# A change to a kernel

A Trainium2 kernel in Tile. Each change is traced through the code before it is run; then its result is given, and at the end why.

## The inputs

From the reference program:

~~~python
kernel_name = 'mk_macaron_d1_jaxref_r8_a7ddfe'
_drawn_inputs = setup_inputs
def setup_inputs(seed: int=0):
    np.random.seed(seed)
    _w = jnp.asarray
    def _L0_attn_setup():
        import jax, jax.numpy as jnp
        import numpy as np
        H = 32
        DN = 128
        DR = 64
        DV = 128
        DQ = DN + DR
        HID = 512
        NEG_INF = -1e+30
        key = jax.random.key(seed)
        k0, k1, k2, k3 = jax.random.split(key, 4)
        B, S = (4, 128)
        hidden_states = jax.random.normal(k0, (B, S, HID), dtype=jnp.float32)
        wq = jax.random.normal(k1, (HID, H * DQ), dtype=jnp.float32) * 0.02
        wkv = jax.random.normal(k2, (HID, H * (DN + DV) + DR), dtype=jnp.float32) * 0.02
        wo = jax.random.normal(k3, (H * DV, HID), dtype=jnp.float32) * 0.02
        return {'hidden_states': hidden_states, 'wq': wq, 'wkv': wkv, 'wo': wo}
    _L0_attn_in = _L0_attn_setup()
    def _L0_ffn_setup():
        import jax, jax.numpy as jnp
        import numpy as np
        BATCH, SEQ, D = (2, 256, 512)
        K, TOPK, RANK = (64, 16, 16)
        ALPHA = 32.0
        SCALING = ALPHA / RANK
        key = jax.random.key(seed)
        k1, k2, k3, k4 = jax.random.split(key, 4)
        x = jax.random.normal(k1, (BATCH, SEQ, D), dtype=jnp.float32)
        A = jax.random.normal(k2, (K, RANK, D), dtype=jnp.float32) * 0.02
        B = jax.random.normal(k3, (K, D, RANK), dtype=jnp.float32) * 0.02
        Wr = jax.random.normal(k4, (K, D), dtype=jnp.float32) * 0.02
        return {'x': x, 'A': A, 'B': B, 'Wr': Wr}
    _L0_ffn_in = _L0_ffn_setup()
    _d = {'L0_attn_hidden_states': _L0_attn_in['hidden_states'], 'L0_attn_wq': _L0_attn_in['wq'], 'L0_attn_wkv': _L0_attn_in['wkv'], 'L0_attn_wo': _L0_attn_in['wo'], 'L0_ffn_A': _L0_ffn_in['A'], 'L0_ffn_B': _L0_ffn_in['B'], 'L0_ffn_Wr': _L0_ffn_in['Wr']}
    _x0 = _d['L0_attn_hidden_states']
    _d['L0_attn_hidden_states'] = jax.random.normal(jax.random.fold_in(jax.random.key(seed), 1), (4, 256, 512), dtype=_x0.dtype)
    del _x0
    return _d
def setup_inputs(seed=0):
    import zlib
    import numpy as np
    out = dict(_drawn_inputs(seed))
    spreads = {}
    factors = {'L0_attn_wq': 4.189, 'L0_ffn_A': 2.73, 'L0_ffn_Wr': 2.896}
    for name, (base, spread) in spreads.items():
        noise = np.random.default_rng([zlib.crc32(name.encode()), seed]).standard_normal(out[name].shape)
        drawn = base * np.exp(spread * noise) if base else spread * noise
        out[name] = jnp.asarray(drawn.astype(out[name].dtype))
    for name, factor in factors.items():
        out[name] = (out[name] * factor).astype(out[name].dtype)
    return out
~~~

## The kernel

This version passes the check below. Parts that the changes do not touch are left out, as marked.

~~~python
import heapq
from contextlib import ExitStack
import concourse.bass as bass
import concourse.tile as tile
from concourse import mybir
from concourse._compat import with_exitstack
from concourse.masks import make_identity
F32 = mybir.dt.float32
AF = mybir.ActivationFunctionType
ALU = mybir.AluOpType
AX = mybir.AxisListType
P = 128
B, S, D = 4, 256, 512
N = B * S
NT = N // P
DC = D // P
H, DN, DR, DV = 32, 128, 64, 128
DQ = DN + DR
HG = 2
NG = H // HG
E, R = 64, 16
KR = E * R
KC = KR // P
SCALE = DQ ** -0.5
EPS = 1e-5
MASKED = -1e30
TAKEN = -3e38
# ... lines 28 to 39 left out
):
    nc = tc.nc
    const = ctx.enter_context(tc.tile_pool(name="const", bufs=1))
    small = ctx.enter_context(tc.tile_pool(name="small", bufs=4))
    scratch = ctx.enter_context(
        tc.tile_pool(name="scratch", bufs=1, space=bass.MemoryType.DRAM)
    )
    turning = ctx.enter_context(
        tc.tile_pool(name="turning", bufs=3, space=bass.MemoryType.DRAM)
    )
    xscope = ctx.enter_context(ExitStack())
    xpool = xscope.enter_context(tc.tile_pool(name="xop", bufs=1))
    vpool = xscope.enter_context(tc.tile_pool(name="wv", bufs=1))
    ps_mm = ctx.enter_context(tc.tile_pool(name="ps_mm", bufs=5, space=bass.MemoryType.PSUM))
    ps_s = ctx.enter_context(tc.tile_pool(name="ps_s", bufs=1, space=bass.MemoryType.PSUM))
    ps_t = ctx.enter_context(tc.tile_pool(name="ps_t", bufs=2, space=bass.MemoryType.PSUM))
    x = const.tile([P, NT, D], F32, tag="x", name="x")
    def load_x(ts):
        for t in ts:
            nc.sync.dma_start(x[:, t, :], x_in[t * P : (t + 1) * P, :])
    load_x((0, 1))
    wr_sb = const.tile([P, DC, E], F32, tag="wr", name="wr_sb")
    nc.sync.dma_start(wr_sb, wr_t.rearrange("(c p) e -> p c e", p=P))
    ident = const.tile([P, P], F32, tag="ident", name="ident")
    make_identity(nc, ident)
    eps = const.tile([P, 1], F32, tag="eps", name="eps")
    nc.gpsimd.memset(eps, EPS)
    warm = const.tile([P, 1], F32, tag="warm", name="warm")
    nc.scalar.activation(warm, eps, AF.Sqrt)
    zeros = const.tile([P, P], F32, tag="zeros", name="zeros")
    nc.vector.memset(zeros, 0.0)
    idle = ps_s.tile([P, 512], F32, tag="s", name="idle")
    for _ in range(14):
        nc.tensor.matmul(idle[:, 0:P], lhsT=zeros, rhs=zeros, start=True, stop=True)
    def norm_stats(ts, name):
        n = len(ts)
        mv = small.tile([P, n, 2], F32, tag="mv", name=f"mv_{name}")
        for j, t in enumerate(ts):
            st = small.tile([P, nc.vector.BN_STATS_DIM], F32, tag="st", name=f"st_{name}_{t}")
            tc.keep_in_program_order(nc.vector.bn_stats(out=st, in_=x[:, t, :]))
            nc.vector.bn_aggr(out=mv[:, j, :], in_=st)
        std = small.tile([P, n], F32, tag="std", name=f"std_{name}")
        nc.scalar.activation(std, mv[:, :, 1], AF.Sqrt, bias=eps)
        minus = small.tile([P, n], F32, tag="minus", name=f"minus_{name}")
        nc.scalar.mul(minus, mv[:, :, 0], -1.0)
        rstd = small.tile([P, n], F32, tag="rstd", name=f"rstd_{name}")
        nc.vector.reciprocal(rstd, std)
        bias = small.tile([P, n], F32, tag="bias", name=f"bias_{name}")
# ... lines 88 to 90 left out
    def normed(pool, ts, name, made=None):
        made = made or [pool.tile([P, D], F32, tag="xn", name=f"xn_{name}_{t}") for t in ts]
        for t, xn, (rstd, bias) in zip(ts, made, norm_stats(ts, f"{name}_{ts[0]}")):
            nc.scalar.activation(xn, x[:, t, :], AF.Identity, bias=bias, scale=rstd)
        return made
    def turned_x(xn, name):
        pt = ps_t.tile([P, DC, P], F32, tag="pt", name=f"ptx_{name}")
        for c in range(DC):
            nc.tensor.transpose(pt[:, c, :], xn[:, c * P : (c + 1) * P], ident)
        return pt
    STEPS = (
# ... lines 102 to 109 left out
    STEPS_LATE = (
# ... lines 111 to 118 left out
    READS = (
        (0, 0, 0), (1, 1, 0), (0, 1, 0), (0, 1, 1), (1, 1, 1), (0, 0, 1), (1, 0, 0), (1, 1, 2)
    )
    LAST = (3, 4, 5, 6)
# ... lines 123 to 137 left out
    def right_sums(eng, t, b11, b12, b21, b22, late=None, pinned=False):
        right, pieces = right_pieces(t, b11, b12, b21, b22)
        late = late or eng
        for piece, on in zip(pieces, (eng, eng, late, late)):
            made = piece(on)
            if pinned:
                tc.keep_in_program_order(made)
                pinned = False
        return right
    def right_pieces(t, b11, b12, b21, b22):
        sums = ((b12, b12, b11), (t[0], b22, b12), (t[1], t[0], b11), (t[2], b21, t[0]))
        pieces = [lambda eng, of=of: eng.tensor_tensor(*of, ALU.subtract) for of in sums]
        return (
            {"M1": b11, "M2": b21, "M3": b22, "M4": t[2], "M5": b12, "M6": t[0], "M7": t[1]},
            pieces,
        )
    def seven(product, read, name, steps=STEPS):
        banks = {}
        for m, b, first, reads in steps:
            if first:
                banks[b] = ps_mm.tile([P, 512], F32, tag="mm", name=f"{name}_{b}")
            product(m, banks[b], first)
            for r in reads:
                read(r, banks[b])
            yield
    def take(steps, n):
        for _ in range(n):
            next(steps, None)
    A_AT = {"M5": 0, "M6": 1, "M7": 2, "M4": 3}
    A_GIVEN = {"M1": (0, 0), "M2": (1, 0), "M3": (1, 1)}
    kept_a = scratch.tile([P, 4, 2, 512], F32, tag="kept_a", name="kept_a")
    kept_b = scratch.tile([P, 4, 4, 256], F32, tag="kept_b", name="kept_b")
    a_v = a_t.rearrange("(c p) k -> p c k", p=P)
    b_v = b_t.rearrange("(c p) d -> p c d", p=P)
    def a_block(k, n):
        return slice(2 * k, 2 * k + 2), slice(512 * n, 512 * n + 512)
    def b_block(k, n):
        return slice(4 * k, 4 * k + 4), slice(256 * n, 256 * n + 256)
    def load_experts(scope, name, side, eng, between):
        pool = scope.enter_context(
            tc.tile_pool(name=f"{name}_w", bufs=1, side=side, reuse_waits="tile")
        )
        b_sb = pool.tile([P, KC, D], F32, tag="b", name=f"b_{name}")
        bt = pool.tile([P, 3, 4, 256], F32, tag="bt", name=f"bt_{name}")
        a_sb = pool.tile([P, DC, KR], F32, tag="a", name=f"a_{name}")
        at = pool.tile([P, 3, 2, 512], F32, tag="at", name=f"at_{name}")
# ... lines 184 to 195 left out
        def keep():
            nc.sync.dma_start(kept_a[:, 0], a_of[1])
            nc.sync.dma_start(kept_a[:, 1:4].rearrange("p t c k -> p (t c k)"), at.rearrange("p t c k -> p (t c k)"))
            nc.sync.dma_start(kept_b[:, 0], b_of[1])
            nc.sync.dma_start(kept_b[:, 1:4].rearrange("p t c d -> p (t c d)"), bt.rearrange("p t c d -> p (t c d)"))
# ... lines 201 to 205 left out
    def load_kept(pool, of, m):
        kept, view, block, shape = (
            (kept_a, a_v, a_block, [P, 2, 512]) if of == "a" else (kept_b, b_v, b_block, [P, 4, 256])
        )
        to = pool.tile(shape, F32, tag=f"{of}_{m}", name=f"{of}_f2_{m}", bufs=1)
        if m in A_GIVEN:
            c, e = block(*A_GIVEN[m])
            nc.sync.dma_start(to, view[:, c, e])
        else:
            nc.sync.dma_start(to, kept[:, A_AT[m]])
        return to
    def ffn(name, pairs, a_sums, b_sums, after, late, aside=None):
        with ExitStack() as scope:
            work = scope.enter_context(
                tc.tile_pool(name=f"{name}_work", bufs=2, side="right", reuse_waits="tile")
            )
            def gates(n, ps):
                sc = work.tile([P, E], F32, tag="sc", name=f"sc_{n}")
                nc.vector.tensor_copy(sc, ps[:, 0:E])
                top = work.tile([P, 8], F32, tag="top", name=f"top_{n}")
                nc.vector.max(out=top, in_=sc)
                left = work.tile([P, E], F32, tag="left", name=f"left_{n}")
# ... lines 228 to 230 left out
                top2 = work.tile([P, 8], F32, tag="top2", name=f"top2_{n}")
                nc.vector.max(out=top2, in_=left)
                left2 = work.tile([P, E], F32, tag="left2", name=f"left2_{n}")
# ... lines 234 to 236 left out
                nmax = work.tile([P, 1], F32, tag="nmax", name=f"nmax_{n}")
# ... lines 238 to 240 left out
                gate = work.tile([P, E], F32, tag="gate", name=f"gate_{n}", bufs=4)
                den = work.tile([P, 1], F32, tag="den", name=f"den_{n}")
# ... lines 243 to 245 left out
                rden = work.tile([P, 1], F32, tag="rden", name=f"rden_{n}")
# ... lines 247 to 249 left out
            def prepare(pair):
# ... lines 251 to 253 left out
                xt = work.tile([P, 2, DC, P], F32, tag="fxT", name=f"fxT_{n}")
# ... lines 255 to 257 left out
                xs = work.tile([P, 4, 2, P], F32, tag="fxs", name=f"fxs_{n}")
# ... lines 259 to 270 left out
                for i, t in enumerate(pair):
                    ps = ps_mm.tile([P, 512], F32, tag="mm", name=f"pr_{name}_{t}")
# ... lines 273 to 282 left out
            def hidden(pair, left, hgs):
                n = f"{name}_{pair[0]}"
                hg = hgs[pair] = work.tile([P, 2, KR], F32, tag="hg", name=f"hg_{n}")
                def product(m, ps, first):
                    for c in range(2):
                        nc.tensor.matmul(
                            ps,
                            lhsT=left[m][:, c, :],
                            rhs=a_right[m][:, c, :],
                            start=first and c == 0,
                            stop=c == 1,
                            skip_group_check=True,
                        )
                def read(r, ps):
                    i, j, adds = READS[r]
                    to = hg[:, i, j * 512 : (j + 1) * 512]
                    if adds == 1:
                        nc.vector.tensor_tensor(to, to, ps, ALU.add)
                    elif adds:
                        nc.vector.tensor_copy(to, ps)
                    else:
                        nc.scalar.copy(to, ps)
# ... lines 305 to 308 left out
            def gated(hg, gate, pinned):
                ek = E // 2
                for j in range(2):
                    for i in range(2):
                        to = hg[:, i, j * 512 : (j + 1) * 512].rearrange("p (e r) -> p e r", r=R)
                        of = gate[i][:, j * ek : (j + 1) * ek].unsqueeze(2)
                        made = nc.gpsimd.tensor_tensor(
                            to, to, of.to_broadcast([P, ek, R]), ALU.mult
                        )
                        if pinned:
                            tc.keep_in_program_order(made)
            def turned(pair, hg):
                n = f"{name}_{pair[0]}"
                hgT = work.tile([P, 2, KC, P], F32, tag="hgT", name=f"hgT_{n}")
                hs = work.tile([P, 3, 4, P], F32, tag="hs", name=f"hs_{n}", bufs=1)
                s1, s2, s4 = (hs[:, i] for i in range(3))
                a11, a12, a21, a22 = (hgT[:, i, j : j + 4] for i in range(2) for j in (0, 4))
                for i, j in ((0, 0), (1, 0), (1, 1), (0, 1)):
                    pool, tag = (ps_t, "pt") if i or j else (ps_s, "s")
                    pt = pool.tile([P, 4, P], F32, tag=tag, name=f"pth_{n}_{i}_{j}")
# ... lines 329 to 345 left out
                def product(m, ps, first):
                    for c in range(4):
                        nc.tensor.matmul(
                            ps[:, 0:256],
                            lhsT=left[m][:, c, :],
                            rhs=b_right[m][:, c, :],
                            start=first and c == 0,
                            stop=c == 3,
                            skip_group_check=True,
                        )
                def read(r, ps):
                    i, j, _ = READS[r]
                    to = x[:, pair[i], j * 256 : (j + 1) * 256]
                    nc.vector.tensor_tensor(to, to, ps[:, 0:256], ALU.add)
# ... lines 360 to 416 left out
    OUTER = {"M1": 0, "M2": 1, "M7": 2, "M4": 3, "M5": 4, "M3": 5, "M6": 6}
    INNER = {"M1": 0, "M2": 1, "M7": 2, "M4": 3, "M5": 4, "M6": 5, "M3": 6}
    xop = [xpool.tile([P, 7, S], F32, tag=f"x{o}", name=f"xop_{o}") for o in range(7)]
    early = [xop[o][:, 6] for o in (6, 5)]
    def inner_sums(o, eng, between=None):
        blocks = [xop[o][:, i] for i in range(4)]
        if o < 2:
            blocks[2] = early[o]
        left_sums(
            eng,
            [xop[o][:, i] for i in (4, 5, 6, 2)],
            *blocks,
            pinned=o > 1,
            between=between,
        )
    def last_outer():
        for of, i in ((early[1], 2), (xop[1][:, 3], 3)):
            tc.keep_in_program_order(
                nc.gpsimd.tensor_tensor(xop[5][:, i], of, xop[6][:, i], ALU.subtract)
            )
# ... lines 437 to 467 left out
    def right_sums_of(p):
        tiles = {}
        def load():
            w = tiles["w"] = opool.tile([P, HG, 512], F32, tag="w", name=f"wo_{p}", bufs=1)
            nc.sync.dma_start(w, wo_v[:, p * HG : (p + 1) * HG, :])
        def one(i):
            w = tiles["w"]
            if i == 0:
                tiles["t"] = opool.tile([P, 3, 256], F32, tag="t", name=f"to_{p}", bufs=1)
            t = [tiles["t"][:, k] for k in range(3)]
            b11, b12, b21, b22 = (
                w[:, k, n * 256 : (n + 1) * 256] for k in range(2) for n in range(2)
            )
            to, a, b = ((b12, b12, b11), (t[0], b22, b12), (t[1], t[0], b11), (t[2], b21, t[0]))[i]
            nc.gpsimd.tensor_tensor(to, a, b, ALU.subtract)
        def keep():
            to = kept_right[p // 4][:, p % 4]
            nc.sync.dma_start(to[:, 0], tiles["w"][:, 0, 256:512])
            nc.sync.dma_start(to[:, 1:4], tiles["t"])
        return load, [lambda i=i: one(i) for i in range(4)], keep
    def two_levels(pool, bufs, name, blocks):
        t, right = {}, {}
        at = {"M1": (0, 0), "M5": (0, 1), "M2": (1, 0), "M3": (1, 1)}
        inner = {"M1": 0, "M5": 1, "M2": 2, "M3": 3, "M6": 4, "M7": 5, "M4": 6}
        def made(m):
            t[m] = pool.tile([P, 7, P], F32, tag="w", name=f"{name}_{m}", bufs=bufs)
            right[m] = {n: t[m][:, i] for n, i in inner.items()}
            if m == "M1":
                right["M7"] = right["M1"]
            return t[m]
        def load(m):
            made(m)
            for i, view in enumerate(blocks(*at[m])):
                nc.sync.dma_start(t[m][:, i : i + 3 : 2], view)
        def less(to, a, b):
            return nc.gpsimd.tensor_tensor(to, a, b, ALU.subtract)
        def plain(m):
            return t[m][:, 0:4]
# ... lines 506 to 517 left out
    FIRST_SUMS = ("T", "M1", "M2", "M6o", "M6", "M5", "M3", "M4o")
    weights = {}
    def begin_qk(p):
        weights["qk", p] = two_levels(
            qkpool,
            7,
            f"wqk_{p}",
            lambda k, n: [view[:, 2 * k : 2 * k + 2, p * HG + n, 0:DN] for view in (wq_v, wk_v)],
        )
    def begin_v(k):
        weights["v", k] = two_levels(
            vpool,
            6,
            f"wv_{k}",
            lambda c, n: [wv_v[:, 2 * c : 2 * c + 2, (2 * k + n) * HG + j] for j in range(HG)],
        )
    def load_all(key):
        for m in ("M1", "M5", "M2", "M3"):
            weights[key][1](m)
    def sum_all(key, pinned=False):
        sums = weights[key][2]
        for name in FIRST_SUMS:
            for one in sums[name]:
                made = one()
                if pinned:
                    tc.keep_in_program_order(made)
                    pinned = False
# ... lines 545 to 560 left out
    def right_pool(scope, name):
        return scope.enter_context(
            tc.tile_pool(name=name, bufs=2, side="right", reuse_waits="tile")
        )
# ... lines 565 to 568 left out
    work = right_pool(attention, "work")
    pairs = right_pool(attention, "pairs")
    mask = pairs.tile([P, 3, P], F32, tag="mask", name="mask", bufs=1)
# ... lines 572 to 584 left out
    BLOCK = ((0, 3), (1, 2))
    def chain(*parts):
        for part in parts:
            yield from part
    def make_qk(p):
# ... lines 590 to 592 left out
        dst = qks[p] = pairs.tile([P, 4, 2, 512], F32, tag="qk", name=f"qk_{p}")
        def part(blocks, r):
            i, j, _ = READS[r]
            return dst[:, blocks, j, i * S : (i + 1) * S]
        def stage(ms, read, name):
            def product(n, ps, first):
                for i, m in enumerate(ms):
                    nc.tensor.matmul(
                        ps[:, i * S : (i + 1) * S],
                        lhsT=right[m][n],
                        rhs=xop[OUTER[m]][:, INNER[n]],
                        start=first and i == 0,
                        stop=True,
                        skip_group_check=True,
                    )
            def read_all(r, ps):
                read(r, ps[:, 0 : len(ms) * S].rearrange("p (m s) -> p m s", s=S))
            yield from seven(product, read_all, f"pqk_{p}_{name}")
        one, base = slice(1, 2), slice(3, 4)
        def add(to, of, ps):
            nc.vector.tensor_tensor(to, of, ps, ALU.add)
        def m1(r, ps):
            to = part(base, r)
            if READS[r][2]:
                add(to, to, ps)
            else:
                nc.scalar.copy(to, ps)
        def onto_copy(blocks):
            def read(r, ps):
                to = part(blocks, r)
                add(to, to if READS[r][2] else part(base, r).to_broadcast(to.shape), ps)
            return read
        def onto(blocks):
            def read(r, ps):
                to = part(blocks, r)
                add(to, to, ps if ps.shape == to.shape else ps.to_broadcast(to.shape))
            return read
        def m47(r, ps):
            two = part(slice(2, 3), r)
            if READS[r][2]:
                both = part(slice(1, 3), r)
                add(both, both, ps)
            else:
                add(two, part(base, r), ps[:, 1:2])
                nc.scalar.copy(part(one, r), ps[:, 0:1])
            if r in LAST:
                nc.gpsimd.tensor_tensor(part(one, r), part(one, r), two, ALU.add)
# ... lines 640 to 654 left out
    vbuf = pairs.tile([P, 6, HG, 512], F32, tag="v", name="vbuf", bufs=1)
    def v_of(p, j, t):
        k, n = divmod(p, 2)
        half, t = divmod(t, 4)
        slot = 2 + 2 * (k % 2) + half if n else half
        return vbuf[:, slot, j, t * P : (t + 1) * P]
# ... lines 661 to 666 left out
            def product(n, ps, first):
                for i, m in enumerate(ms):
                    for t in range(2):
                        nc.tensor.matmul(
                            ps[:, i * S + t * P : i * S + (t + 1) * P],
                            lhsT=xop[OUTER[m]][:, INNER[n], t * P : (t + 1) * P],
                            rhs=right[m][n],
                            start=first and i == 0 and t == 0,
                            stop=True,
                            skip_group_check=True,
                        )
            def read_all(r, ps):
                i, j, adds = READS[r]
                def part(slots):
                    return vbuf[:, slots, j, i * S : (i + 1) * S]
                of = ps[:, 0 : len(ms) * S].rearrange("p (m s) -> p m s", s=S)
                read(part, adds, of, r)
# ... lines 684 to 687 left out
        def add(to, of, ps):
            nc.vector.tensor_tensor(to, of, ps, ALU.add)
        def m1(part, adds, ps, r):
            if adds:
                add(part(one), part(one), ps)
            else:
                nc.scalar.copy(part(one), ps)
        def onto_copy(slots):
            def read(part, adds, ps, r):
                to = part(slots)
                add(to, to if adds else part(one).to_broadcast(to.shape), ps)
            return read
        def onto(slots):
            def read(part, adds, ps, r):
                to = part(slots)
                add(to, to, ps if ps.shape == to.shape else ps.to_broadcast(to.shape))
            return read
        def m47(part, adds, ps, r):
            if adds:
                both = part(slice(1, u + 2, u))
                add(both, both, ps)
            else:
                add(part(two), part(one), ps[:, 1:2])
                nc.scalar.copy(part(second), ps[:, 0:1])
            if r in LAST:
                nc.gpsimd.tensor_tensor(part(second), part(second), part(two), ALU.add)
# ... lines 714 to 737 left out
    LEFT_AT = {"M1": 0, "M7": 1, "M2": 2, "M4": 3, "M5": 4, "M6": 5, "M3": 6}
    RIGHT_AT = {"M5": 0, "M6": 1, "M7": 2, "M4": 3}
    GIVEN = {"M1": (0, 0), "M2": (1, 0), "M3": (1, 256)}
    kept_left = [
        scratch.tile([P, 4, 7, 512], F32, tag=f"left_{k}", name=f"left_{k}") for k in range(NG // 4)
    ]
    kept_right = [
        scratch.tile([P, 4, 4, 256], F32, tag=f"right_{k}", name=f"right_{k}") for k in range(NG // 4)
    ]
    def keep_first(p):
        nc.sync.dma_start(kept_left[p // 4][:, p % 4, 0], attns[p][:, 0, 0:512])
    def left_sums_of(p):
        tiles = {}
# ... lines 751 to 753 left out
        def one(i):
            if i == 0:
                tiles["s"] = hold.tile([P, 3, 512], F32, tag="so", name=f"so_{p}", bufs=1)
            s = [tiles["s"][:, k] for k in range(3)]
            o, a, b, op = (
                (s[0], a21, a22, ALU.add),
                (s[1], s[0], a11, ALU.subtract),
                (s[2], a12, s[1], ALU.subtract),
                (a21, a11, a21, ALU.subtract),
            )[i]
            eng.tensor_tensor(o, a, b, op)
        def keep(parts):
            blocks = attns[p].rearrange("p j (h t) -> p (j h) t", h=2)
            for i in parts:
                nc.sync.dma_start(to[:, i], blocks[:, i] if i < 4 else tiles["s"][:, i - 4])
        return [lambda i=i: one(i) for i in range(4)], keep
    def keep_last(p):
        blocks = attns[p].rearrange("p j (h t) -> p (j h) t", h=2)
        nc.sync.dma_start(kept_left[p // 4][:, p % 4, 2:4], blocks[:, 2:4])
    outer = {}
    OUT_ORDER = ("M1", "M2", "M6", "M5", "M3", "M7", "M4")
    IN_ORDER = ("M1", "M2", "M6", "M5", "M7", "M3", "M4")
    stream = {}
    def out_products():
        operands, tiles = {}, {}
        L_AT = {"M1": 0, "M7": 1, "M2": 2, "M4": 3, "M5": 4, "M6": 5, "M3": 6}
        R_AT = {"M1": 0, "M5": 1, "M2": 2, "M3": 3, "M6": 4, "M7": 5, "M4": 6}
        SUMS = (
# ... lines 782 to 790 left out
        def from_dram(k, g):
            m, of = OUT_ORDER[k // 4], k % 4
            of_g = slice(2 * g, 2 * g + 2)
            left = kept_left[of][:, of_g, LEFT_AT[m]]
            if m in GIVEN:
                h, d = GIVEN[m]
                h += 8 * of + 4 * g
                return left, wo_v[:, h : h + 3 : 2, d : d + 256]
            return left, kept_right[of][:, of_g, RIGHT_AT[m]]
        def load_first(g, bufs=7):
            of_l, of_r = from_dram(0, g)
            if g == 0:
                free = [
                    qkpool.tile([P, 7, P], F32, tag="w", name=f"o_first_{i}", bufs=bufs)
# ... lines 805 to 815 left out
        def sums_first(g):
            for side, (to, a, b, op) in SUMS:
                for part in tiles[0, g][2:3] if side else tiles[0, g][0:2]:
                    nc.vector.tensor_tensor(part[:, to], part[:, a], part[:, b], op)
                yield
        def load(k, groups=(0, 1)):
            m, of = OUT_ORDER[k // 4], k % 4
            if 0 in groups:
                pool, n = (outer["pool"], 1) if k > 6 and k % 4 == 3 else (stream["pool"], 3)
                tiles[k] = (
                    pool.tile([P, 2, 7, S], F32, tag="l", name=f"ol_{m}_{of}", bufs=n),
                    pool.tile([P, 2, 7, P], F32, tag="r", name=f"or_{m}_{of}", bufs=n),
# ... lines 828 to 833 left out
        def sums(k, groups=slice(0, 2)):
            for side, (to, a, b, op) in SUMS:
                of = tiles[k][side][:, groups]
                nc.vector.tensor_tensor(of[:, :, to], of[:, :, a], of[:, :, b], op)
                yield
        def operand(k, n, g, t):
            cols = slice(t * P, (t + 1) * P)
            if k == 0:
                parts = tiles[0, g]
                return parts[t][:, L_AT[n]], parts[2][:, R_AT[n]]
            left, right = tiles[k]
            return left[:, g, L_AT[n], cols], right[:, g, R_AT[n]]
        def block(i, j):
            return x[:, 4 * i : 4 * i + 4, j * 256 : (j + 1) * 256]
        def read(m, banks):
            if m == "M1":
                y = outer["pool"].tile([P, 4, 256], F32, tag="u", name="yu", bufs=1)
                outer["u"] = y
            else:
                y = outer["pool"].tile([P, 4, 256], F32, tag="y", name=f"y_{m}", bufs=1)
# ... lines 854 to 862 left out
            def add(to, of, more):
                nc.vector.tensor_tensor(to, of, more, ALU.add)
# ... lines 865 to 876 left out
                yield
            u = outer["u"]
            for to, of in {
                "M1": ((block(0, 0), u),),
                "M2": ((block(0, 0), y),),
                "M6": ((u, y), (block(0, 1), u)),
                "M5": ((block(0, 1), y), (block(1, 1), y)),
                "M3": ((block(0, 1), y),),
                "M7": ((u, y), (block(1, 0), u), (block(1, 1), u)),
                "M4": ((block(1, 0), y),),
            }[m]:
                add(to, to, of)
                yield
        def accumulators(k):
            pools = (ps_t, ps_mm, ps_t, ps_s) if k % 8 else 4 * (ps_mm,)
            tags = {ps_t: "pt", ps_mm: "mm", ps_s: "s"}
            return [
                pool.tile([P, 512], F32, tag=tags[pool], name=f"po_{OUT_ORDER[k // 4]}_{i}")
                for i, pool in enumerate(pools)
            ]
        steps = 4 * len(OUT_ORDER)
        outer["load"] = load
        load_first(0)
        yield
        load_first(1)
        yield
        yield from sums_first(0)
        reading = iter(())
        for k in range(steps):
            for ahead in range(2 + (k > 4), 3 + (k > 3)):
                if 4 < k + ahead < steps:
                    load(k + ahead)
            if k % 4 == 0:
                banks = accumulators(k)
            summing = sums(k + 1, slice(0, 1) if k == 2 else slice(0, 2)) if k + 1 < steps else iter(())
            late = sums_first(1) if k == 0 else sums(3, slice(1, 2)) if k == 3 else iter(())
            for i in range(14):
                g, (n, at) = i // 7, (IN_ORDER[i % 7], i % 7)
                if i > 2 or k > 0:
                    take(late, 2)
                if 2 <= i < 10 and k > 0 or i > 7:
                    take(summing, 1 + (k == 0))
                if i % 2 == 0:
                    take(reading, 1)
                for t in range(2):
                    cols = at % 2 * 256 + t * P
                    lhsT, rhs = operand(k, n, g, t)
                    nc.tensor.matmul(
                        banks[at // 2][:, cols : cols + P],
                        lhsT=lhsT,
                        rhs=rhs,
                        start=k % 4 == 0 and g == 0 and at % 2 == 0 and t == 0,
                        stop=True,
                        skip_group_check=True,
                    )
                yield
            tiles.pop(k, None)
            take(summing, 8)
            if k % 4 == 3:
                take(reading, 100)
                reading = read(OUT_ORDER[k // 4], banks)
        take(reading, 100)
    def probs(h, b, by_dma=True):
        n = f"{h}_{b}"
        p, j = divmod(h, HG)
        half, a = divmod(b, 2)
        qT, kT = (qks[p][:, BLOCK[half][j], i, a * S : (a + 1) * S] for i in range(2))
        ps = ps_s.tile([P, 512], F32, tag="s", name=f"ps_{n}")
        nc.tensor.matmul(ps[:, 0:P], lhsT=qT[:, 0:P], rhs=kT[:, 0:P], start=True, stop=True)
        nc.tensor.matmul(ps[:, P : 3 * P], lhsT=qT[:, P : 2 * P], rhs=kT, start=True, stop=True)
        s = work.tile([P, 3 * P], F32, tag="s", name=f"s_{n}", bufs=3)
        least = small.tile([P, 2], F32, tag="least", name=f"least_{n}")
        den = small.tile([P, 2], F32, tag="aden", name=f"aden_{n}")
        rden = small.tile([P, 2], F32, tag="arden", name=f"arden_{n}")
        parts = (slice(0, P), slice(P, 3 * P))
        for i, cols in enumerate(parts):
            nc.vector.tensor_tensor_reduce(
                out=s[:, cols],
                in0=ps[:, cols],
                in1=mask_f[:, cols],
                scale=-SCALE,
                scalar=-TAKEN,
                op0=ALU.add,
                op1=ALU.min,
                accum_out=least[:, i : i + 1],
            )
        yield
        for i, cols in enumerate(parts):
            nc.scalar.activation(
                s[:, cols],
                s[:, cols],
                AF.Exp,
                bias=least[:, i : i + 1],
                scale=-1.0,
                accum_out=den[:, i : i + 1],
            )
        yield
        nc.vector.reciprocal(rden, den)
        if not by_dma:
            for i, cols in enumerate(parts):
                nc.scalar.mul(s[:, cols], s[:, cols], rden[:, i : i + 1])
            pTs[h, b] = s
            return
        pn = ps_t.tile([P, 4, 3, 32], F32, tag="pt", name=f"pn_{n}")
        for i, cols in enumerate(parts):
            nc.scalar.mul(
                pn[:, :, i : 2 * i + 1, :].rearrange("p k t c -> p t k c"),
                s[:, cols].rearrange("p (t k c) -> p t k c", k=4, c=32),
                rden[:, i : i + 1],
            )
        yield
        nc.vector.transpose(s, pn.rearrange("p k t c -> p (k t c)"))
        moved = turning.tile([P, 4, 96], F32, tag="moved", name=f"moved_{n}")
        for q in range(4):
            nc.sync.dma_start(
                moved[:, q].rearrange("(k r) x -> r k x", r=32),
                s[32 * q : 32 * q + 32].rearrange("r (k x) -> r k x", k=4),
            )
        yield
        pT = pTs[h, b] = work.tile([P, 4, 3, 32], F32, tag="pT", name=f"pT_{n}")
        nc.sync.dma_start(pT.rearrange("p q t c -> p (q t c)"), moved.rearrange("p q x -> p (q x)"))
    pTs = {}
    def turn(h, b):
        s = pTs[h, b]
        pt = ps_t.tile([P, 3, 4, 32], F32, tag="pt", name=f"ptp_{h}_{b}")
        for i in range(3):
            nc.tensor.transpose(
                pt[:, i].rearrange("p q c -> p (q c)"), s[:, i * P : (i + 1) * P], ident
            )
        pT = pTs[h, b] = work.tile([P, 4, 3, 32], F32, tag="pT", name=f"pT_{h}_{b}")
        nc.scalar.copy(pT.rearrange("p q t c -> p t q c"), pt)
    def attend(h, b):
        n = f"{h}_{b}"
        p, j = divmod(h, HG)
        if p not in attns:
            attns[p] = hold.tile([P, HG, N], F32, tag="attn", name=f"attn_{p}")
        of = pTs.pop((h, b)).rearrange("p q t c -> p t q c")
        po = ps_t.tile([P, 512], F32, tag="pt", name=f"pa_{n}")
        nc.tensor.matmul(
            po[:, 0 : 2 * P],
            lhsT=v_of(p, j, 2 * b),
            rhs=of[:, 0:2],
            start=True,
            stop=False,
        )
        nc.tensor.matmul(
            po[:, P : 2 * P],
            lhsT=v_of(p, j, 2 * b + 1),
            rhs=of[:, 2:3],
            start=False,
            stop=True,
        )
        nc.scalar.copy(attns[p][:, j, b * S : (b + 1) * S], po[:, 0:S])
    v_by[0] = v_stages(0)
    begin_qk(0)
    load_all(("qk", 0))
    sum_all(("qk", 0))
    written_out = ExitStack()
    written_out.enter_context(tc.manual_schedule(engines={mybir.EngineType.PE}))
    first_qk = make_qk(0)
    first_v = chain(*(v_by[0][m] for m in ("M1", "M2", "M6", "M4M7")))
    def first_products(n):
        for _ in range(n):
            take(first_v, 1)
            take(first_qk, 1)
    first_products(2)
    take(first_layer, 1)
    first_products(5)
    take(first_layer, 1)
    tc.keep_in_program_order(weights["v", 0][2]["T3"][0]())
    tc.keep_in_program_order(weights["qk", 0][2]["T3"][0]())
    first_products(7)
    inner_sums(6, nc.gpsimd, last_outer)
    inner_sums(2, nc.gpsimd)
    inner_sums(3, nc.gpsimd)
    inner_sums(4, nc.gpsimd)
    inner_sums(5, nc.gpsimd)
    first_products(7)
    EngineType = mybir.EngineType
    ENGINES = {EngineType.PE, EngineType.DVE, EngineType.Activation, EngineType.Pool, EngineType.SP}
    FIRST_UNITS = (
        "gggg",
        "tgggfffbfffffvfvfvfv",
        "tfvfvfvbfvfvfvf",
        "tfvfvbfvfv",
        "tqqvqqbqqvqqq",
        "tqqvqqbqqvqqq",
        "tqqvqqbqqvqqq",
        "tqqvqqbqqvqqq",
    )
    Q_SUMS = {
        0: ("M6o", "M2", "M6"),
        2: ("T3", "M4o"),
        3: ("M5",),
        4: ("M3",),
    }
    Q_NEXT = {7: ("T", "M1")}
    Q_LOADS = {6: ("M1", "M5"), 7: ("M2", "M3")}
    V_LOADS = {3: ("M1", "M5", "M2"), 5: ("M3",)}
    V_SUMS = ({4: ("T",), 5: ("M1", "M2"), 6: ("M6o",), 7: ("M6",)}, {1: ("T3",), 3: ("M4o",), 5: ("M5",), 6: ("M3",)})
    LEFT_SUMS = ({3: (0, 1), 4: (2, 3)}, {4: (0, 1), 5: (2,), 6: (3,)})
    RIGHT_SUMS = ({1: (0, 1, 2, 3)}, {0: (0, 1), 1: (2, 3)})
    LEFT_STORES = (
        {2: (0, 2), 3: (3,), 5: (4, 5), 8: (1, 6)},
        {2: (0, 2), 4: (3,), 8: (4, 5), 9: (1, 6)},
        {2: (0, 2), 4: (3,), 5: (4, 5), 7: (1, 6)},
    )
    def merged(p):
        q = [0.43 * m for m in (1, 2, 2, 1, 1) for _ in range(7)]
        v = [0.89] * 14 if p % 2 else [0.44] * (21 if p < NG - 2 else 14)
        at, out, total = [0, 0.0, 0, 0.0], [], (sum(q), sum(v) * (1 if p < NG - 2 else 1.4))
        while at[0] < len(q) or at[2] < len(v):
            of_v = at[2] < len(v) and (at[0] == len(q) or at[3] / total[1] < at[1] / total[0])
            k, of, i = ("v", v, 2) if of_v else ("q", q, 0)
            cost = of[at[i]]
            out.append((k, cost))
            at[i] += 1
            at[i + 1] += cost
        return out
    units = [(h, b) for h in range(H) for b in range(B)]
    def sums_of(p, unit):
        found = []
        def some(key, names):
            if key in weights:
                for name in names:
                    found.extend(weights[key][2][name])
        if p < NG - 2:
            some(("qk", p + 2), Q_NEXT.get(unit, ()))
        if p > 1:
            some(("v", p // 2 + 1), V_SUMS[p % 2].get(unit, ()))
            some(("qk", p + 1), Q_SUMS.get(unit, ()))
        elif unit == 2:
            some(("qk", 2), ("T3",))
        if p < NG - 1:
            found.extend(lefts[p - 1][0][i] for i in LEFT_SUMS[p % 2].get(unit, ()))
            found.extend(rights[p - 1][1][i] for i in RIGHT_SUMS[p % 2].get(unit, ()))
            if p == NG - 2 and unit == 5:
                found.extend(rights[NG - 2][1])
        elif unit == 4:
            found.extend(rights[NG - 1][1])
        return found
    rights = [right_sums_of(p) for p in range(NG)]
    lefts = {}
    clock, events = [0.0], []
    def later(time, what, *of):
        heapq.heappush(events, (time, len(events) + 1000 * len(order), what, of))
        order.append(None)
    order = []
    def goes_on(time):
        clock[0] += time
        while events and events[0][0] <= clock[0]:
            _, _, what, of = heapq.heappop(events)
            what(*of)
    def turn_at(h, b):
        turn(h, b)
        clock[0] += 0.33
    def attend_at(h, b):
        attend(h, b)
        clock[0] += 0.65
    def classic(number):
        return number < 8 or number >= 8 * NG - 10
    EXP, MUL, TURN, BACK, PRODUCT = 1.9, 3.4, 5.2, 9.0, 14.5
    CLASSIC = 5.6, 6.8
    def written(p, unit, steps, streams, transfers):
        number = 8 * p + unit
        unit_of = units[number]
        t = clock[0]
        made = probs(*unit_of, not classic(number))
        next(made)
        todo = sums_of(p, unit)
        done, n = 0, len(todo)
        later(t + EXP, take, made, 1)
        later(t + MUL, take, made, 1)
        later(t + 2.5, transfers)
        if classic(number):
            later(t + CLASSIC[0], turn_at, *unit_of)
            later(t + CLASSIC[1], attend_at, *unit_of)
        else:
            later(t + TURN, take, made, 1)
            later(t + BACK, take, made, 1)
            later(t + PRODUCT, attend_at, *unit_of)
        if number == 8 * NG - 9:
            for i in range(8):
                later(t + 2.2 + 0.4 * i, take, streams_o, 1)
        goes_on(0.65)
        for i, (k, cost) in enumerate(steps):
            take(streams[k], 1)
            while done < n and (done + 0.5) / n <= (i + 1) / len(steps):
                todo[done]()
                done += 1
            goes_on(cost)
    def last_transfers(unit):
        load = outer["load"]
        if unit == 1:
            load(2)
        elif unit == 2:
            rights[NG - 1][0]()
        elif unit == 3:
            keep_first(NG - 1)
            load(3, (0,))
        elif unit == 4:
            lefts[NG - 2][1]((0, 2, 3))
        elif unit == 5:
            load(3, (1,))
            lefts[NG - 2][1]((1, 4))
        elif unit == 6:
            load(4)
            rights[NG - 1][2]()
        elif unit == 7:
            lefts[NG - 2][1]((5, 6))
    for p in range(NG):
        last = p == NG - 1
        streams = {"q": make_qk(p + 1), "v": make_v(p), "f": first_qk, "g": first_v}
        if p == NG - 2:
            streams_o = out_products()
        if p == 0:
            for unit in range(HG * B):
                made = probs(*units[unit], False)
                for _ in made:
                    pass
                for k in FIRST_UNITS[unit]:
                    if k in "tb":
                        if unit:
                            (turn if k == "t" else attend)(*units[unit - 1])
                    else:
                        take(streams[k], 1)
            for k in "fgqv":
                take(streams[k], 100)
            written_out.close()
            written_out.enter_context(tc.manual_schedule(engines=ENGINES))
            rights[0][0]()
            later(1.0, turn_at, *units[7])
            later(2.2, attend_at, *units[7])
            continue
        if last:
            xscope.close()
            streaming = ExitStack()
            stream["pool"] = streaming.enter_context(
                tc.tile_pool(name="stream", bufs=3, reuse_waits="tile")
            )
            streams["o"] = streams_o
            outer["load"](1)
            parts = [[("o", 0.44)] * n for n in (6, 6, 6, 5, 5, 5, 6, 6)]
        else:
            steps = merged(p)
            share = sum(cost for _, cost in steps) / 8
            parts, t = [[] for _ in range(8)], 0.0
            for step in steps:
                parts[min(7, int((t + 0.5 * step[1]) / share))].append(step)
                t += step[1]
        for unit in range(HG * B):
            if unit == 2:
                lefts[p - 1] = left_sums_of(p - 1)
            def transfers(p=p, unit=unit):
                if p < NG - 2:
                    if unit == min(Q_LOADS):
                        begin_qk(p + 2)
                    for m in Q_LOADS.get(unit, ()):
                        weights["qk", p + 2][1](m)
                k = p // 2 + 1
                if p % 2 == 0 and 2 * k < NG:
                    if unit == min(V_LOADS):
                        begin_v(k)
                        v_by[k] = v_stages(k)
                    for m in V_LOADS.get(unit, ()):
                        weights["v", k][1](m)
                for back in (1, 2):
                    if p - back >= 0 and not (p == NG - 1 and back == 1):
                        stores = LEFT_STORES[2 if p - back == NG - 3 else (p - back + 1) % 2].get(unit + 8 * (back - 1), ())
                        if stores:
                            lefts[p - back][1](stores)
                if p == NG - 1:
                    last_transfers(unit)
                    return
                if unit == (3 if p == NG - 2 else 4 - p % 2):
                    rights[p - 1][2]()
                if unit == (3 if p == NG - 2 else 5):
                    rights[p][0]()
                if p == NG - 2:
                    if unit == 6:
                        take(streams_o, 1)
                    if unit == 7:
                        rights[NG - 2][2]()
                        take(streams_o, 1)
            if p == NG - 1 and unit == 3:
                for one in lefts[p - 1][0]:
                    one()
            written(p, unit, parts[unit], streams, transfers)
        for k in "qv":
            take(streams[k], 100)
    projecting = streams_o
    done = 45
    while events:
        take(projecting, 1)
        goes_on(0.44)
        done += 1
    keep_last(NG - 1)
    lefts[NG - 1] = left_sums_of(NG - 1)
    for one in lefts[NG - 1][0]:
        one()
    written_out.close()
    def store(_, pair):
        yield
        for t in pair:
            for d in (slice(0, 256), slice(256, 512)):
                nc.sync.dma_start(out[t * P : (t + 1) * P, d], x[:, t, d])
    second_layer = None
    for step in range(done, 8 * 7 * 7):
        if step == 55:
            lefts[NG - 1][1]((1, 4, 5, 6))
            attention.close()
            outer["pool"] = right_pool(ctx, "outer")
        if step == 14 * 8:
            f2_weights = right_pool(ctx, "f2_w")
            a_right, b_right = {}, {}
            second_layer = ffn(
                "f2",
                [(t, t + 1) for t in range(0, NT, 2)],
                lambda: a_right,
                lambda: b_right,
                after=store,
                late=False,
            )
        if second_layer and step % 28 == 0 and len(a_right) < 7:
            m = ("M1", "M2", "M6", "M5", "M7", "M3", "M4")[len(a_right)]
            a_right[m] = load_kept(f2_weights, "a", m)
        if step in (8 * 7 * 5 + 36, 8 * 7 * 6 + 20):
            next(second_layer)
        take(projecting, 1)
    take(projecting, 1)
    streaming.close()
    late_weights = ctx.enter_context(tc.tile_pool(name="f2_wb", bufs=1, reuse_waits="tile"))
    for m in ("M1", "M2", "M6", "M5", "M7", "M3", "M4"):
        b_right[m] = load_kept(late_weights, "b", m)
    for _ in second_layer:
        pass
def kernel(
    L0_attn_hidden_states,
    L0_attn_wq,
    L0_attn_wkv,
    L0_attn_wo,
    L0_ffn_A,
    L0_ffn_B,
    L0_ffn_Wr,
):
    import numpy as np
    import concourse.bacc as bacc
    from concourse.bass_utils import run_bass_kernel_spmd
    given = {
        "x": np.asarray(L0_attn_hidden_states).reshape(N, D),
        "wq": np.asarray(L0_attn_wq),
        "wkv": np.asarray(L0_attn_wkv),
        "wo": np.asarray(L0_attn_wo),
        "a_t": np.asarray(L0_ffn_A).reshape(KR, D).T,
        "b_t": np.asarray(L0_ffn_B).transpose(0, 2, 1).reshape(KR, D),
        "wr_t": np.asarray(L0_ffn_Wr).T,
    }
    nc = bacc.Bacc("TRN2", target_bir_lowering=False, num_devices=1)
    arrays, args = {}, []
    for name, a in given.items():
        a = np.ascontiguousarray(a)
        arrays[f"in_{name}"] = a
        args.append(
            nc.dram_tensor(f"in_{name}", a.shape, mybir.dt.from_np(a.dtype), kind="ExternalInput").ap()
        )
    args.append(nc.dram_tensor("out_x", (N, D), F32, kind="ExternalOutput").ap())
    with tile.TileContext(nc) as tc:
        macaron_kernel(tc, *args)
    r = run_bass_kernel_spmd(nc, [arrays], core_ids=[0])
    return r.results[0]["out_x"].reshape(B, S, D)
~~~

## The check

Each version is built for the chip and then run in the instruction-level simulator with its race detector on. The run must end, and the outputs must be finite and agree with the reference within bounds. A version can fail by a data race, a semaphore race, a deadlock, NaN or inf, wrong values, a read of memory that it has not written, or a refusal by the build. The simulator fills memory that was never written with NaN and refuses most reads of bytes that still belong to an earlier tile. Tile gives a tile its slot at its first write; tiles of one tag take their slots in the order in which the code first writes them, while other ready work may be reordered; a deadlock over slots is found when the kernel is built.

## Change 1, to the kernel above

~~~diff
--- before.py
+++ after.py
@@ -1074,12 +1074,12 @@
     Q_LOADS = {6: ("M1", "M5"), 7: ("M2", "M3")}
     V_LOADS = {3: ("M1", "M5", "M2"), 5: ("M3",)}
     V_SUMS = ({4: ("T",), 5: ("M1", "M2"), 6: ("M6o",), 7: ("M6",)}, {1: ("T3",), 3: ("M4o",), 5: ("M5",), 6: ("M3",)})
-    LEFT_SUMS = ({3: (0, 1), 4: (2, 3)}, {4: (0, 1), 5: (2,), 6: (3,)})
+    LEFT_SUMS = ({4: (0, 1), 5: (2, 3)}, {4: (0, 1), 5: (2,), 6: (3,)})
     RIGHT_SUMS = ({1: (0, 1, 2, 3)}, {0: (0, 1), 1: (2, 3)})
     LEFT_STORES = (
-        {2: (0, 2), 3: (3,), 5: (4, 5), 8: (1, 6)},
-        {2: (0, 2), 4: (3,), 8: (4, 5), 9: (1, 6)},
-        {2: (0, 2), 4: (3,), 5: (4, 5), 7: (1, 6)},
+        {4: (0, 2), 5: (3,), 6: (4, 5), 8: (1, 6)},
+        {4: (0, 2), 5: (3,), 8: (4, 5), 9: (1, 6)},
+        {4: (0, 2), 5: (3,), 6: (4, 5), 7: (1, 6)},
     )
     def merged(p):
         q = [0.43 * m for m in (1, 2, 2, 1, 1) for _ in range(7)]
@@ -1135,8 +1135,8 @@
         clock[0] += 0.65
     def classic(number):
         return number < 8 or number >= 8 * NG - 10
-    EXP, MUL, TURN, BACK, PRODUCT = 1.9, 3.4, 5.2, 9.0, 14.5
-    CLASSIC = 5.6, 6.8
+    EXP, MUL, TURN, BACK, PRODUCT = 1.9, 3.4, 5.2, 10.0, 17.5
+    CLASSIC = 6.2, 7.4
     def written(p, unit, steps, streams, transfers):
         number = 8 * p + unit
         unit_of = units[number]
~~~

### Trace

1. The diff, hunk by hunk.
 - `LEFT_SUMS[0]` moves the even-`p` sums from units 3 and 4 to units 4 and 5 (`attns[p-1]`, tag `so`).
 - `LEFT_STORES` moves most stores of `kept_left` later. Keys that remain or become: 4, 5, 6, 7, 8, 9.
 - `BACK` goes from 9.0 to 10.0 (first write of tag `pT`, two buffers in `work`). `PRODUCT` goes from 14.5 to 17.5 (`attend`, the last read of `pT`).
 - `CLASSIC` goes from (5.6, 6.8) to (6.2, 7.4): `turn_at` also first-writes `pT`, and `attend_at` reads it.

2. Left sums and stores: can a sum read `attns[p-1]` before its last `attend` is written in the code? The last unit's `attend` falls 17.5 after that unit starts. For `p` = 13, `q` costs 21.07 and `v` costs 12.46, so a unit takes about 33.53/8 + 0.65 + 0.65 = 5.5. The event falls about 3.2 units on, within unit 2 of the next `p`; with the shorter units of `p` = 14, within unit 3. Sums at unit 4 follow it.

3. Are stored tiles made before their stores? Block 1 is overwritten by sum 3, and tiles 4 to 6 come from sums 0 to 2. Even `p` sums at 4 and 5 and stores (4, 5) at 6, (1, 6) at 7 or 8. Odd `p` sums at 4, 5, 6 and stores at 8 and 9. Each sum precedes its store. Part of `left_sums_of` is left out, but the printed lines keep the order.

4. Steady `pT` rotation: unit k+2 takes the slot of unit k. Its first write falls at 2T + 10.0 after unit k starts, and k's `attend` falls at 17.5. This needs T above 3.75. The units here take about 4.5 to 5.5, so the order holds. Tag `s` has three buffers and is last read by the DMA at `TURN`, 5.2, before 3T.

5. The change to `classic`: `number >= 8 * NG - 10` gives 118, so units 116 and 117 go by DMA and 118 and 119 go by `turn`. All lie in `p` = 14, as units 4, 5, 6, 7. Their `pT` order is 116, 117, 118, so 118 takes the slot of 116. Which is written first, `attend` of 116 or `turn` of 118?

6. The distance from the start of 116 to that of 118, by `merged(14)`: `q` totals 21.07, `v` is 14 × 0.44 = 6.16, and share is 27.23/8 = 3.404. A `v` goes when `at[3]/8.624 < at[1]/21.07`, about one per 1.075 of `q`.
 - At `q` = 9.03, nine `v` are out, at 12.99. The next `q` has its middle at 13.42, in part 3, and ends at 13.85. Part 4 starts there.
 - At `q` = 13.33, thirteen `v` are out, at 19.05. A `q` follows to 19.91, then a `v` with middle 20.13, in part 5, to 20.35. The next `q`, middle 20.78, is in part 6.
 - Parts 4 and 5 therefore hold 6.50. Two `goes_on(0.65)` add 1.30. With a period near 4.6, the attends of 113 and 114 fall inside and add 1.30. The distance is about 9.1; a third attend would make it 9.75.

7. Times counted from the start of 116:
 - `pT` of 117 by `BACK`: about 4.5 + 10.0 = 14.5.
 - `turn(118)`: 9.1 + 6.2 = 15.3.
 - `attend(118)`: 9.1 + 7.4 = 16.5.
 - `attend(116)`: 17.5.
 
 Even at a distance of 9.75, `attend(118)` is at 17.15, ahead of 17.5. The old numbers gave `attend(116)` at 14.5 and `turn(118)` at 14.7, in the right order. `heapq` pops by these absolute times, so the new order is the order of the code.

8. Is the reversed order harmful? `manual_schedule(engines=ENGINES)` covers PE and Activation, so the written order stands. `nc.scalar.copy(pT..., pt)` of 118 needs the slot that 116 holds until its two matmuls in `attend(116)`. On PE, `attend(118)` stands before them and has `rhs=of[:, 0:2]` from that very copy. The Trainium skill's TensorE page says that matmuls start and complete in program order and only LDWEIGHTS are pulled ahead; with the written order fixed on PE by `manual_schedule`, 116's matmuls cannot pass. The copy waits for 116, 116 waits behind 118, and 118 waits for the copy: a cycle.

9. Could `pT` of 118 take another slot? `work` has `bufs=2` and the `pT` calls give no other count. The other slot holds 117, whose `attend` is later still, near 22. No slot is free.

10. Weighing: the retimed sums and stores keep their order, and steady units keep theirs. Lines of `make_v` and `v_stages` are left out, so reuse of `vbuf` under later attends stays undecided. The `pT` cycle at unit 118 follows from the fixed order alone and is met when slots are assigned in the build. The forecast is a deadlock.

Verdict before the run: it deadlocks (chance of passing: 5 in 100).

### Result

The version deadlocked.

~~~text
DeadlockException: Deadlock detected!
Tile pT_29_2_8502 (needed by I-8503, InstTensorCopy from kernel.py::1007) is waiting for a slot of tag 'pT' of pool 'work' (bufs=2); all of that tag's slots are held by pT_29_0_8443, pT_29_1_8493.
If the tiles on a line above must be live at the same time, raise bufs= for their tag or give some of them another tag.
  line 1343, in kernel: with tile.TileContext(nc) as tc:
~~~

## Trying a fix

Step 8 found this fault: pT_29_2 is unit 118, and pT_29_0 and pT_29_1 are units 116 and 117, whose reads PRODUCT = 17.5 puts too late. A repair must shorten that delay for these two units; more buffers would cost space.

~~~diff
--- before.py
+++ after.py
@@ -1155,5 +1155,5 @@
             later(t + TURN, take, made, 1)
             later(t + BACK, take, made, 1)
-            later(t + PRODUCT, attend_at, *unit_of)
+            later(t + (13.5 if number >= 8 * NG - 12 else PRODUCT), attend_at, *unit_of)
         if number == 8 * NG - 9:
             for i in range(8):
~~~

The attend of 116 now falls at 13.5, before the turn of 118 at about 15; 117 likewise precedes 119. Both still follow BACK at 10.0. Unit 115 keeps 17.5, and 117 needs its slot at about 19 after 115 starts. No buffer is added. The remaining risk is vbuf: late attends of even pairs may meet slot 0 being rewritten, and its stage order is left out. A pass is likely. Chance of passing: 80 in 100.

The patched version passed the check.

The run confirms that moving the attends of 116 and 117 to 13.5 ends the deadlock; the patched version was not run on a chip. It cures the fault for the check, giving up the late attend for those two units. No run tested the other hunks alone. "A repair must shorten that delay" is too strong: a later turn for 118 and 119 would also keep the order.

## Why change 1 failed

Where `manual_schedule(engines=ENGINES)` fixes the order, the release of a slot must not wait, through data or through the order of an engine, for the very write that needs the slot. Here the rule binds through two `pT` buffers and through the written order that `manual_schedule` fixes on PE. Before the change `attend(116)` at 14.5 came ahead of `turn(118)` at about 9.1 + 5.6 = 14.7 and of `attend(118)` at about 9.1 + 6.8 = 15.9; the cycle of step 8 needs `attend(118)` ahead of `attend(116)`.

On a chip. The build stops while the instructions are being ordered, so no program exists and nothing reaches a chip.

The trace in hindsight. The verdict before the run was right. Steps 6 to 8 decided it: distance 9.1 (6.50 + 1.30 + 1.30 recounts), then the PE order that closes the cycle. Step 9 matches the message's two holders.

Step 2 is wrong in "with the shorter units of `p` = 14, within unit 3": the last unit of `p` = 13 takes about 5.5, leaving 12.0, and 12.0/4.6 = 2.6, so unit 2. Its conclusion stands.

Step 3 rests partly on the left-out lines of `left_sums_of`, for which block is overwritten. The doubt on `vbuf` in step 10 is settled for the simulator: the patched version keeps `PRODUCT` at 17.5 for numbers 8 to 115. The retimed sums and stores also stand there.

To carry over. When delays that place instructions in a fixed written order are changed, recheck each reuse of a slot, above all where units switch to a shorter path: with two slots, and the other one still held, the old unit's last read must not wait, through data or through the written order, for the first write two units later. Writing the read before that write is enough where the read waits for nothing written behind that write; behind a reader of that write on the same in-order engine it is too late.
